# A change to a kernel

A Trainium2 kernel in raw Bass. Each change is traced through the code before it is run; then its result is given, and at the end why.

## The inputs

From the reference program:

~~~python
kernel_name = 'mk_pixart_resid_d1_seqx_r4_2f8f26'
~~~

The reference program's inputs, by name, type and shape:

~~~text
x: float32 [2, 1024, 256]
ctx_1024: float32 [2, 154, 256]
condB_tau: float32 [2]
fside_BxS2_0: float32 [2, 154]
L0_xcond_Wq: float32 [256, 256]
L0_xcond_bq: float32 [256]
L0_xcond_Wk: float32 [256, 256]
L0_xcond_bk: float32 [256]
L0_xcond_Wv: float32 [256, 256]
L0_xcond_bv: float32 [256]
L0_xcond_Wo: float32 [256, 256]
L0_xcond_bo: float32 [256]
L0_ffn_router_w: float32 [256, 8]
L0_ffn_router_b: float32 [8]
L0_ffn_w1: float32 [8, 256, 2048]
L0_ffn_b1: float32 [8, 2048]
L0_ffn_w2: float32 [8, 1024, 256]
L0_ffn_b2: float32 [8, 256]
~~~

## The kernel

This version passes the check below. Parts that the changes do not touch are left out, as marked.

~~~python
from contextlib import ExitStack
import numpy as np
import concourse.bass as bass
from concourse import mybir
ALU = mybir.AluOpType
ACT = mybir.ActivationFunctionType
AX_X = mybir.AxisListType.X
F32 = mybir.dt.float32
BF16 = mybir.dt.bfloat16
I32 = mybir.dt.int32
U32 = mybir.dt.uint32
P = 128
BATCH, SEQ, DIM = 2, 1024, 256
HEADS, HDIM = 16, 16
CTX = 154
CTX_PAD = 160
HEAD_ROWS = 128
REST = CTX - HEAD_ROWS
EXPERTS, HIDDEN = 8, 1024
EPS = 1e-5
SCALE = HDIM ** -0.5
TOKENS = BATCH * SEQ
TILES = TOKENS // P
CHUNK = 512
CHUNKS = TOKENS // CHUNK
TPC = CHUNK // P
KD = DIM // P
GROUPS = HEADS // 4
SLOT_TILES = TOKENS // P + EXPERTS - 1
QUARTERS = 4
HQ = HIDDEN // QUARTERS
# ... lines 32 to 39 stand in the diff
HEADS_PER_BANK = BANK // CTX
SCORE_BANKS = -(-HEADS // HEADS_PER_BANK)
UNITS_PER_GROUP = 5
UNITS = GROUPS * UNITS_PER_GROUP
EXPERT_W = KD * 2 * HQ + KH * DIM
EARLY_EXPERTS = 2
MAX_AT = 0
# ... lines 47 to 53 stand in the diff
RING = 3
def constants():
    p = np.arange(P)
    parts = {
# ... lines 58 to 65 left out
        "one8": np.ones((P, EXPERTS)),
        "spare_row": TOKENS + np.stack([np.tile(p[:, None], (1, SLOT_TILES)),
# ... lines 68 to 71 left out
    at, spans = 0, {}
# ... lines 73 to 76 left out
CONSTANTS, SPANS = constants()
def build(nc, x, ctx_t, tau, delta, wq, bq, wk, bk, wv, bv, wo, bo, rw, rb, weights, b1, b2, const, ones, minus_ones, out,
          q_parts, k_parts, d_parts, rows):
    ctx = ExitStack()
    early = ExitStack()
    with ctx:
        def sb(name, shape, dt=F32, stack=ctx):
            return stack.enter_context(nc.sbuf_tensor(name, shape, dt))
        def bank(name):
            return ctx.enter_context(nc.psum_tensor(name, [P, BANK], F32))
        def sem(name):
            return ctx.enter_context(nc.semaphore(name))
        consts = sb("consts", [P, CONSTANTS.shape[1]])
        slot_row = sb("slot_row", [P, 2, SLOT_TILES], U32)
        tile_expert = sb("tile_expert", [1, SLOT_TILES], I32)
        def const_of(name):
            return consts[:, SPANS[name][0]:SPANS[name][1]]
        ident = const_of("ident")
        ident_b = sb("ident_b", [P, P], BF16)[:, :]
        b1_sb = sb("b1_sb", [P, QUARTERS * EXPERTS, HIDDEN_BLOCKS])
        sb("first_experts", [P, EARLY_EXPERTS * EXPERT_W], stack=early)
        q_stack = sb("q_stack", [P, 3, HEADS, CHUNK], BF16, early)
        xn = sb("xn", [P, 2, TPC, DIM], stack=early)
        xn_t = sb("xn_t", [P, KD, CHUNK], stack=early)
        q_split = sb("q_split", [P, KD, 3, CHUNK], BF16, early)
        q_rest = sb("q_rest", [P, KD, CHUNK], stack=early)
# ... lines 103 to 108 stand in the diff
        max_split = sb("max_split", [P, TPC, 3, HEADS], BF16, early)
        max_t = sb("max_t", [P, 2, CHUNK], BF16, early)
        v_main = sb("v_main", [P, BATCH, HEADS, 32], stack=early)
        v_rest = sb("v_rest", [P, BATCH, GROUPS, 4, 32], stack=early)
        probs = sb("probs", [P, PROBS, CHUNK], stack=early)
        x_sb = sb("x_sb", [P, TILES, DIM], stack=early)
        attn_t = sb("attn_t", [P, 2, GROUPS, CHUNK], stack=early)
        inverse = sb("inverse", [P, TPC, HEADS], stack=early)
        attn = sb("attn", [P, TPC, DIM], stack=early)
        attn_nt = sb("attn_nt", [P, TPC, KD, P], stack=early)
        row_buf = sb("row_buf", [P, TPC, 2 * DIM], stack=early)
        x2n_t = sb("x2n_t", [P, TPC, KD, P], stack=early)
        bo_sb = sb("bo_sb", [P, DIM], stack=early)
        wo_sb = sb("wo_sb", [P, KD, DIM], stack=early)
        rw_sb = sb("rw_sb", [P, KD, EXPERTS], stack=early)
        rb_sb = sb("rb_sb", [P, EXPERTS], stack=early)
        bq_sb = sb("bq_sb", [P, KD], stack=early)
        bk_sb = sb("bk_sb", [P, KD], stack=early)
# ... lines 127 to 143 left out
        v_tmp = sb("v_tmp", [P, BATCH, 2, DIM], stack=setup)
        ctx_sb = sb("ctx_sb", [P, KD, BATCH, CTX_PAD], stack=setup)
        k_full = sb("k_full", [P, BATCH, KD, CTX_PAD], stack=setup)
        k_rest = sb("k_rest", [P, BATCH, KD, CTX_PAD], stack=setup)
        k_split = sb("k_split", [P, BATCH, KD, 3, CTX_PAD], BF16, setup)
        delta_sb = sb("delta_sb", [BATCH, CTX], stack=setup)
# ... lines 150 to 180 left out
        hidden = sb("hidden", [P, RING, HIDDEN_BLOCKS, P])
        gate = sb("gate", [P, RING, KH, P])
        act_ut = sb("act_ut", [P, RING, KH, P])
        y_acc = sb("y_acc", [P, SLOT_TILES, DIM])
        slot_xt = sb("slot_xt", [P, SLOT_TILES, KD, P])
# ... lines 186 to 191 stand in the diff
        s_k_inputs = sem("s_k_inputs")
        s_v_inputs = sem("s_v_inputs")
        s_out_weights = sem("s_out_weights")
        s_delta = sem("s_delta")
# ... lines 196 to 207 stand in the diff
        s_out = sem("s_out")
        warm_ready = sem("warm_ready")
# ... lines 210 to 215 stand in the diff
        v_ready = sem("v_ready")
        v_copied = sem("v_copied")
# ... lines 218 to 230 left out
        o_turned = sem("o_turned")
        on_turned = sem("on_turned")
# ... lines 233 to 238 stand in the diff
        max_parts = sem("max_parts")
        mt_ready = sem("mt_ready")
# ... lines 241 to 269 left out
        def stack_slot(c):
            return (c + 2) % 3
        def out_ps(t):
            n = t % TPC if t >= TILES - TPC else 0
            return (work_ps, score_ps, st_ps, o_ps)[n]
# ... lines 275 to 281 left out
        STEPS = SCORE_BANKS * TPC
        SCHEDULE = [(c, i) for c in range(-1, CHUNKS) for i in range(STEPS)] + [(CHUNKS, 0), (CHUNKS, 1)]
        def due(c, i, step):
            chunk, n = divmod(STEPS * (c - 1) + i - step, STEPS)
            return [TPC * chunk + n // OUT_PERIOD] if 0 <= chunk < CHUNKS - 1 and n in range(0, TPC * OUT_PERIOD, OUT_PERIOD) else []
        def score_bank(c, i):
            return (score_ps + st_ps)[i % 4] if c == 0 else score_ps[i % 2]
# ... lines 289 to 370 stand in the diff
                    sp.wait_ge(st_ready, UNITS * c)
                    sp.wait_ge(max_loaded, 16 * CHUNKS)
# ... lines 373 to 376 left out
            sp.wait_ge(st_ready, UNITS * CHUNKS)
# ... lines 378 to 380 left out
            sp.wait_ge(pv_done, UNITS * CHUNKS)
            sp.dma_start(b2_sb[:, :, :].rearrange("p e n -> p (e n)"),
                         b2.rearrange("(o n) -> o n", o=1).to_broadcast([P, EXPERTS * DIM])).then_inc(s_biases, 16)
# ... lines 384 to 395 left out
        def _(pool):
            pool.memset(row_buf[:, 0, :], 0.0).then_inc(pool_ready, 1)
            pool.memset(minus_half[:, :], -0.5).then_inc(pool_ready, 1)
            pool.memset(k_stack[0:STACK, :, :, CTX:CTX_PAD], 0.0).then_inc(pool_ready, 1)
            pool.memset(v_main[:, :, :, :], 0.0).then_inc(pool_ready, 1)
            pool.memset(v_rest[:, :, :, :, :], 0.0).then_inc(pool_ready, 1)
            def power(var, rstd, mv, t0, n, signal):
                pool.tensor_scalar(var[:, t0:t0 + n], mv[:, t0:t0 + n, 1], EPS, None, ALU.add).then_inc(pool_step, 1)
                count[0] += 1
                pool.wait_ge(pool_step, count[0])
                pool.tensor_tensor(rstd[:, t0:t0 + n], var[:, t0:t0 + n], minus_half[:, 0:n],
                                   ALU.pow).then_inc(signal, 1)
            count = [0]
            def power1(c):
                pool.wait_ge(ln1_stats, c + 1)
                if c == 0:
                    pool.wait_ge(pool_ready, 2)
                power(var1, rstd1, mv1, TPC * c, TPC, rstd1_done)
            def add_bo(c):
                pool.wait_ge(ln1_done, c + 1)
                if c == 0:
                    pool.wait_ge(s_out_weights, 64)
                at = x_sb[:, TPC * c:TPC * (c + 1), :]
                pool.tensor_tensor(at, at, bo_sb[:, :].rearrange("p (o n) -> p o n", o=1).to_broadcast([P, TPC, DIM]),
# ... lines 420 to 423 left out
            power1(0)
            power1(1)
            pool.wait_ge(s_v_inputs, 32)
            pool.wait_ge(s_consts, 16)
            pool.wait_ge(pool_ready, 5)
            mask = const_of("rest_rows")
            wide = mask.rearrange("p (o j q) -> p o j q", o=1, q=1).to_broadcast([P, GROUPS, 4, HDIM])
            for b in range(BATCH):
                pool.wait_ge(v_copied, 2 * b + 1)
                pool.tensor_tensor(v_main[:, b, :, 0:HDIM], v_tmp[:, b, 0, :].rearrange("p (h d) -> p h d", d=HDIM),
                                   bv_sb[:, :].rearrange("p (h d) -> p h d", d=HDIM), ALU.add).then_inc(v_done, 1)
                pool.wait_ge(v_copied, 2 * b + 2)
                pool.tensor_tensor(v_tmp[:, b, 1, :], v_tmp[:, b, 1, :], bv_sb[:, :], ALU.add).then_inc(v_biased, 1)
                pool.wait_ge(v_biased, b + 1)
                pool.tensor_tensor(v_rest[:, b, :, :, 0:HDIM],
                                   v_tmp[:, b, 1, :].rearrange("p (g j d) -> p g j d", g=GROUPS, j=4), wide,
                                   ALU.mult).then_inc(v_done, 1)
# ... lines 441 to 456 stand in the diff
                power2(t)
            pool.wait_ge(routed, 2)
            pool.wait_ge(zeros_stored, 16)
            for n in range(TPC):
                pool.wait_ge(rows_stored[n], 16 * CHUNKS)
            def gather(j):
# ... lines 463 to 465 left out
                pool.indirect_dma_start(slot_in[:, j % GATHERS, :], None, rows,
# ... lines 467 to 469 left out
            pool.wait_ge(s_biases, 32)
# ... lines 471 to 483 left out
        @block.tensor
        def _(pe):
# ... lines 486 to 497 stand in the diff
                        ins = pe.transpose(work_ps[k][:, P * t:P * (t + 1)], xn[:, c % 2, t, P * k:P * (k + 1)], ident)
                    ins.then_inc(xt_ready, 1)
# ... lines 500 to 529 stand in the diff
                ins.then_inc(score_ready, 1)
            def turn_max(c):
                pe.wait_ge(max_parts, c + 1)
# ... lines 533 to 539 stand in the diff
                                       max_split[:, t, :, :].rearrange("p w h -> p (w h)"), ident_b)
                ins.then_inc(mt_ready, 1)
            def scores_t(c, u):
# ... lines 543 to 548 stand in the diff
                    pe.wait_ge(probs_ready, n - 1)
                g, j = u // UNITS_PER_GROUP, u % UNITS_PER_GROUP - 1
                if j < 0:
                    for j in range(4):
                        ins = pe.matmul(st_ps[n % 2][32 * j:32 * j + 32, :],
                                        k_stack[0:STACK_T, c // 2, 4 * g + j, HEAD_ROWS:CTX_PAD],
                                        q_stack[0:STACK_T, stack_slot(c), 4 * g + j, :], start=True, stop=True)
                else:
                    ins = pe.matmul(st_ps[n % 2][:, :], k_stack[0:STACK_T, c // 2, 4 * g + j, 0:HEAD_ROWS],
                                    q_stack[0:STACK_T, stack_slot(c), 4 * g + j, :], start=True, stop=True)
# ... lines 559 to 575 left out
            def turn_o(t):
# ... lines 577 to 582 left out
                if c == CHUNKS - 1:
                    pe.wait_ge(max_done, STEPS * CHUNKS)
                    pe.wait_ge(probs_ready, UNITS * CHUNKS)
                pe.wait_ge(q_rest_done, KD * CHUNKS)
# ... lines 587 to 590 left out
            def turn_on(t):
# ... lines 592 to 596 left out
                pe.wait_ge(mt_copied, min(t // TPC + 2, CHUNKS))
# ... lines 598 to 600 left out
            def project_out(t):
# ... lines 602 to 604 left out
                if t == 0:
                    pe.wait_ge(s_out_weights, 64)
# ... lines 607 to 610 left out
            def turn_x2(t):
# ... lines 612 to 614 left out
                for k in range(KD):
                    ins = pe.transpose(out_ps(t)[1][:, P * k:P * (k + 1)], row_buf[:, t % TPC, P * k:P * (k + 1)], ident)
                ins.then_inc(x2t_ready, 1)
            def route(t):
# ... lines 619 to 625 left out
                    pe.wait_ge(x2_done, t + 1)
                for k in range(KD):
# ... lines 628 to 646 stand in the diff
                                    start=(k == 0), stop=(k == KD - 1))
# ... lines 648 to 660 stand in the diff
                for chunk, unit in unit_due(c, i, 0):
                    scores_t(chunk, unit)
                for chunk, unit in unit_due(c, i, 1):
                    if unit % UNITS_PER_GROUP == 0:
                        values_rest(chunk, unit // UNITS_PER_GROUP)
                    if unit % UNITS_PER_GROUP == UNITS_PER_GROUP - 1:
                        values(chunk, unit // UNITS_PER_GROUP)
                if 0 <= c < CHUNKS and i == MAX_AT:
                    turn_max(c)
                for at, step in ((ROUTE, route), (TURN_O, turn_o), (PROJECT, project_out), (TURN_X2, turn_x2),
                                 (TURN_ON, turn_on)):
                    for t in due(c, i, at):
# ... lines 673 to 678 left out
            pe.matmul(score_ps[0][:, 0:TILES * EXPERTS], upper_b[:, :], hot, start=True, stop=True).then_inc(count_ready, 1)
            pe.matmul(score_ps[1][:, 0:TILES * EXPERTS], ones_b[:, :], hot, start=True, stop=True).then_inc(count_ready, 1)
# ... lines 681 to 703 left out
            def down(n, j, buffer):
                slot_used(y_added, pe, n, j)
                pe.wait_ge(u_ready, n + 1)
                for k in range(KH):
                    at = KD * 2 * HQ + k * DIM
# ... lines 709 to 736 left out
        def _(act):
            def copy_xt(c):
                for k in range(KD):
# ... lines 740 to 742 left out
                    act.activation(xn_t[:, k, :], work_ps[k][:, :], ACT.Copy).then_inc(xt_copied, 1)
            def q_highs(c):
                if c == 0:
# ... lines 746 to 753 stand in the diff
                act.wait_ge(mt_ready, c + 1)
                if c >= 2:
                    act.wait_ge(max_loaded, 16 * (c - 1))
                act.activation(max_t[0:3 * HEADS, c % 2, :], work_ps[1][0:3 * HEADS, 0:CHUNK // 2].bitcast(BF16),
                               ACT.Copy).then_inc(mt_copied, 1)
            def load_max(c):
                act.wait_ge(mt_copied, c + 1)
                act.dma_start(q_stack[STACK:STACK_T, stack_slot(c), :, :],
                              max_t[0:3 * HEADS, c % 2, :]).then_inc(max_loaded, 16)
            def exps(c, u):
# ... lines 764 to 767 left out
                act.activation(probs[:, n % PROBS, :], st_ps[n % 2][:, :], ACT.Exp, scale=SCALE).then_inc(probs_ready, 1)
            def copy_o(c, g):
# ... lines 770 to 773 left out
                act.activation(attn_t[:, c % 2, g, :], o_ps[group % 2][:, :], ACT.Copy).then_inc(o_copied, 1)
            def copy_on(t):
# ... lines 776 to 778 left out
                act.activation(attn_nt[:, t % TPC, :, :].rearrange("p k n -> p (k n)"), out_ps(t)[1][:, 0:DIM],
                               ACT.Copy).then_inc(on_copied, 1)
            def copy_x2(t):
                act.wait_ge(x2t_ready, t + 1)
                if t >= TPC:
# ... lines 784 to 797 stand in the diff
                for t in due(c, i, COPY_X2):
                    copy_x2(t)
# ... lines 800 to 808 stand in the diff
                for chunk, unit in unit_due(c, i, 1):
                    if unit % UNITS_PER_GROUP == UNITS_PER_GROUP - 1:
                        copy_o(chunk, unit // UNITS_PER_GROUP)
# ... lines 812 to 814 left out
            def copy_in(j):
                act.wait_ge(xin_ready, j + 1)
                act.activation(slot_xt[:, j, :, :].rearrange("p k n -> p (k n)"), xin_ps[j % 2][:, 0:DIM],
                               ACT.Copy).then_inc(xin_copied, 1)
            def move_w1(n, j, buffer):
                slot_used(h_ready, act, n, j)
                act.activation(w1_now[:, j % RING, :, :].rearrange("p k n -> p (k n)"),
                               w_sb[:, bass.ds(buffer + experts[j], 1), 0:KD * 2 * HQ].rearrange("p o n -> p (o n)"),
                               ACT.Copy).then_inc(w1_moved, 1)
# ... lines 824 to 858 left out
        def _(dve):
            count = [0]
            def step(ins):
                ins.then_inc(dve_step, 1)
                count[0] += 1
            def settle():
                dve.wait_ge(dve_step, count[0])
            def split3(full, rest, high, mid, low, signal):
# ... lines 867 to 873 left out
                dve.tensor_tensor(low, rest, mid, ALU.subtract).then_inc(signal, 1)
            def stats1_of(c):
                dve.wait_ge(s_x[c], 16)
                for t in range(TPC * c, TPC * (c + 1)):
                    step(dve.bn_stats(stats1[:, t, :], x_sb[:, t, :]))
                settle()
                for t in range(TPC * c, TPC * (c + 1)):
                    ins = dve.bn_aggr(mv1[:, t, :], stats1[:, t, :])
                ins.then_inc(ln1_stats, 1)
            def norm1(c):
                dve.wait_ge(rstd1_done, c + 1)
                if c >= 2:
                    dve.wait_ge(xt_ready, KD * (c - 1))
                for t in range(TPC):
                    n = TPC * c + t
                    ins = dve.tensor_scalar(xn[:, c % 2, t, :], x_sb[:, n, :], mv1[:, n, 0:1], rstd1[:, n:n + 1],
                                            ALU.subtract, ALU.mult)
                ins.then_inc(ln1_done, 1)
            def rest_of_q(c):
                for m in range(KD):
# ... lines 894 to 904 stand in the diff
                    step(dve.tensor_scalar(k_full[:, b, m, :], ps[m][:, 0:CTX_PAD], bk_sb[:, m:m + 1], tau_sb[:, b:b + 1],
                                           ALU.add, ALU.mult))
                split3(k_full[:, b, :, :], k_rest[:, b, :, :], k_split[:, b, :, 0, :], k_split[:, b, :, 1, :],
# ... lines 908 to 926 stand in the diff
            step(dve.memset(ones_b[:, :], 1.0))
# ... lines 928 to 935 stand in the diff
                                  ALU.max).then_inc(max_done, 1)
            def split_max(c):
# ... lines 938 to 942 left out
            def normalise(t):
                dve.wait_ge(o_turned, t + 1)
                o = out_ps(t)[0][:, :].rearrange("p (h n) -> p h n", n=32)
                step(dve.reciprocal(inverse[:, t % TPC, :], o[:, :, HDIM]))
                settle()
                if t >= TPC:
                    dve.wait_ge(on_turned, t - TPC + 1)
                dve.tensor_tensor(attn[:, t % TPC, :].rearrange("p (h d) -> p h d", d=HDIM), o[:, :, 0:HDIM],
                                  inverse[:, t % TPC, :].rearrange("p (h o) -> p h o", o=1).to_broadcast([P, HEADS, HDIM]),
                                  ALU.mult).then_inc(on_ready, 1)
            def residual(t):
                dve.wait_ge(proj_ready, t + 1)
                if t == 0:
                    dve.wait_ge(zeros_stored, 16)
# ... lines 957 to 960 left out
                dve.tensor_tensor(row_buf[:, t % TPC, DIM:2 * DIM], out_ps(t)[0][:, 0:DIM], x_sb[:, t, :],
                                  ALU.add).then_inc(x2_done, 1)
            def stats2_of(t):
                dve.wait_ge(x2_done, t + 1)
                step(dve.bn_stats(stats2[:, t, :], row_buf[:, t % TPC, DIM:2 * DIM]))
                settle()
                dve.bn_aggr(mv2[:, t, :], stats2[:, t, :]).then_inc(ln2_stats, 1)
            def norm2(t):
                dve.wait_ge(rstd2_done, t + 1)
                dve.tensor_scalar(row_buf[:, t % TPC, 0:DIM], row_buf[:, t % TPC, DIM:2 * DIM], mv2[:, t, 0:1],
                                  rstd2[:, t:t + 1], ALU.subtract, ALU.mult).then_inc(ln2_done, 1)
            def logits_of(t):
                dve.wait_ge(logits_ready, t + 1)
                if t == 0:
# ... lines 975 to 981 stand in the diff
                        do(t)
                if c + 1 < CHUNKS:
                    maxes(c + 1, i)
                    if i == STEPS - 1:
# ... lines 986 to 995 stand in the diff
            def wide_e(ap):
                return ap.rearrange("p (t o) -> p t o", o=1).to_broadcast([P, TILES, EXPERTS])
            def row_e(ap):
                return ap.rearrange("p (o e) -> p o e", o=1).to_broadcast([P, TILES, EXPERTS])
            dve.wait_ge(logits_done, TILES)
            step(dve.tensor_reduce(best[:, :], logits[:, :, :], AX_X, ALU.max))
            settle()
            step(dve.tensor_tensor(key[:, :, :], logits[:, :, :], wide_e(best[:, :]), ALU.is_equal))
            settle()
            step(dve.tensor_tensor(key[:, :, :], key[:, :, :], row_e(const_of("first_expert")), ALU.mult))
            settle()
            step(dve.tensor_reduce(best[:, :], key[:, :, :], AX_X, ALU.max))
            settle()
# ... lines 1009 to 1079 left out
            def bias(n, j, first):
# ... lines 1081 to 1083 left out
                dve.tensor_tensor(hidden[:, j % RING, :, :], h_ps[j % RING][:, :].rearrange("p (m n) -> p m n", n=P),
                                  b1_now.to_broadcast([P, HIDDEN_BLOCKS, P]), ALU.add).then_inc(biased, 1)
# ... lines 1086 to 1095 left out
            dve.wait_ge(s_biases, 32)
# ... lines 1097 to 1106 left out
            with dve.Fori(1, QUARTERS, 1) as q:
                first = dve.snap(q * EXPERTS)
# ... lines 1109 to 1119 left out
def kernel(**inputs):
# ... lines 1121 to 1127 left out
    arrays = {
# ... lines 1129 to 1142 left out
        "minus_ones": np.tile(np.where(np.arange(CTX_PAD) < CTX, -1.0, 0.0).astype(mybir.dt.np(BF16)),
# ... lines 1144 to 1152 left out
    args.append(nc.dram_tensor("q_parts", (CHUNKS, DIM, 3, CHUNK), BF16).ap())
    args.append(nc.dram_tensor("k_parts", (BATCH, DIM, 3, CTX_PAD), BF16).ap())
    args.append(nc.dram_tensor("d_parts", (BATCH, 3, CTX), BF16).ap())
    args.append(nc.dram_tensor("rows", (TOKENS + P, 2 * DIM), F32).ap())
# ... lines 1157 to 1159 left out
~~~

## The check

Each version is built for the chip and then run in the instruction-level simulator with its race detector on. The run must end, and the outputs must be finite and agree with the reference within bounds. A version can fail by a data race, a semaphore race, a deadlock, NaN or inf, wrong values, a read of memory that it has not written, or a refusal by the build. The simulator fills memory that was never written with NaN and refuses most reads of bytes that still belong to an earlier tile.

## Change 1, to the kernel above

~~~diff
--- before.py
+++ after.py
@@ -32,8 +32,8 @@
 KH = HQ // P
 HIDDEN_BLOCKS = 2 * KH
 BANK = 512
-Q_PARTS = (0, 0, 1, 1, 0, 2)
-K_PARTS = (0, 1, 0, 1, 2, 0)
+Q_PARTS = (0, 0, 0, 1, 1, 2)
+K_PARTS = (0, 1, 2, 0, 1, 0)
 SPLIT = len(Q_PARTS) * HDIM
 STACK = SPLIT + 3
 STACK_T = STACK + 3
@@ -47,7 +47,13 @@
 UNIT_AT = 5
 OUT_PERIOD = 4
 TURN_O, NORMALISE, TURN_ON, COPY_ON, PROJECT, RESIDUAL, NORM2, TURN_X2, COPY_X2, ROUTE, LOGITS = 2, 3, 4, 5, 5, 6, 8, 10, 11, 12, 13
-Q_AT = {2: (-1, 17), 3: (0, 18)}
+STATS1_AT = {2: (0, 2), 3: (0, 9)}
+NORM1_AT = {2: (0, 4), 3: (0, 11)}
+TURN_X_AT = {2: (0, 6), 3: (0, 13)}
+PROJECT_Q_AT = {1: (-1, 3), 2: (0, 7), 3: (0, 14)}
+SPLIT_Q_AT = {1: (-1, 8), 2: (0, 9), 3: (0, 16)}
+HALF = HEADS // KD
+PAIRS = len(Q_PARTS)
 PROBS = 6
 WARM_UPS = 20
 GATHERS = 4
@@ -103,6 +109,8 @@
         k_stack = sb("k_stack", [P, BATCH, HEADS, CTX_PAD], BF16, early)
         wq_sb = sb("wq_sb", [P, KD, DIM], stack=early)
         wk_sb = sb("wk_sb", [P, KD, DIM], stack=early)
+        wq_by_digit = sb("wq_by_digit", [P, KD, DIM], stack=early)
+        wk_by_digit = sb("wk_by_digit", [P, KD, DIM], stack=early)
         wv_sb = sb("wv_sb", [P, KD, DIM], stack=early)
         row_max = sb("row_max", [P, 2, TPC, HEADS], stack=early)
         max_rest = sb("max_rest", [P, TPC, HEADS], stack=early)
@@ -186,6 +194,7 @@
         banks = [bank(f"bank{n}") for n in range(8)]
         score_ps, st_ps, o_ps, work_ps = banks[0:2], banks[2:4], banks[4:6], banks[6:8]
         h_ps, y_ps, xin_ps = banks[0:3], banks[3:6], banks[6:8]
+        s_ident = sem("s_ident")
         s_consts = sem("s_consts")
         s_x = [sem(f"s_x{c}") for c in range(CHUNKS)]
         s_q_weights = sem("s_q_weights")
@@ -196,12 +205,12 @@
         s_biases = sem("s_biases")
         s_quarter = [sem(f"s_quarter{q}") for q in range(QUARTERS)]
         quarter_ready = sem("quarter_ready")
-        k_stored = [sem(f"k_stored{b}") for b in range(BATCH)]
         d_stored = sem("d_stored")
+        ones_first = sem("ones_first")
         ones_loaded = sem("ones_loaded")
+        minus_loaded = sem("minus_loaded")
         k_loaded = [sem(f"k_loaded{b}") for b in range(BATCH)]
-        q_stored = sem("q_stored")
-        q_loaded = [sem(f"q_loaded{c}") for c in range(CHUNKS)]
+        q_loaded = [[sem(f"q_loaded{c}_{m}") for m in range(KD)] for c in range(CHUNKS)]
         rows_stored = [sem(f"rows_stored{n}") for n in range(TPC)]
         zeros_stored = sem("zeros_stored")
         gathered = [sem(f"gathered{n}") for n in range(GATHERS)]
@@ -210,6 +219,8 @@
         pool_ready = sem("pool_ready")
         dve_step = sem("dve_step")
         pool_step = sem("pool_step")
+        wk_ready = sem("wk_ready")
+        wq_ready = sem("wq_ready")
         k_ready = sem("k_ready")
         k_split_done = sem("k_split_done")
         d_split_done = sem("d_split_done")
@@ -233,6 +244,7 @@
         on_copied = sem("on_copied")
         q_high = sem("q_high")
         q_rest_done = sem("q_rest_done")
+        q_mid = sem("q_mid")
         q_low = sem("q_low")
         score_ready = sem("score_ready")
         max_done = sem("max_done")
@@ -289,82 +301,86 @@
         def unit_due(c, i, lag):
             chunk, unit = divmod(STEPS * c + i - UNIT_AT - lag, STEPS)
             return [(chunk, unit)] if 0 <= chunk < CHUNKS and unit < UNITS else []
-        def q_due(c, i, step):
-            return [chunk for chunk, at in Q_AT.items() if (c, i) == (at[0], at[1] + step)]
+        def q_due(c, i, table):
+            return [chunk for chunk, at in table.items() if (c, i) == at]
+        def score_step(i):
+            bank_of, t = divmod(i, TPC)
+            first = HEADS_PER_BANK * bank_of
+            return t, first, min(HEADS_PER_BANK, HEADS - first)
+        def by_digit(w, m):
+            return w[:, :, P * m:P * (m + 1)].rearrange("p k (h d) -> p k d h", d=HDIM)
         @block.sync
         def _(sp):
-            sp.dma_start(x_sb[:, 0:TPC, :], x[0:CHUNK, :].rearrange("(t p) d -> p t d", p=P)).then_inc(s_x[0], 16)
-            sp.dma_start(consts[:, :], const).then_inc(s_consts, 16)
-            sp.dma_start(wq_sb[:, :, :], wq.rearrange("(k p) n -> p k n", p=P)).then_inc(s_q_weights, 16)
-            sp.dma_start(bq_sb[:, :], bq).then_inc(s_q_weights, 16)
+            def load_x(c):
+                sp.dma_start(x_sb[:, TPC * c:TPC * (c + 1), :],
+                             x[CHUNK * c:CHUNK * (c + 1), :].rearrange("(t p) d -> p t d", p=P)).then_inc(s_x[c], 16)
+            load_x(0)
+            sp.dma_start(consts[:, 0:P], const[:, 0:P]).then_inc(s_ident, 16)
             for dst, src in ((ctx_sb[:, :, :, :].rearrange("p k b s -> p (k b) s"), ctx_t),
                              (wk_sb[:, :, :], wk.rearrange("(k p) n -> p k n", p=P)),
-                             (bk_sb[:, :], bk),
+                             (bk_sb[:, :], bk.rearrange("(h d) m -> d h m", d=HDIM)),
                              (tau_sb[:, :], tau.rearrange("(o b) -> o b", o=1).to_broadcast([P, BATCH]))):
                 sp.dma_start(dst, src).then_inc(s_k_inputs, 16)
-            sp.dma_start(delta_sb[:, :], delta).then_inc(s_delta, 16)
+            load_x(1)
             sp.dma_start(wv_sb[:, :, :], wv.rearrange("(k p) n -> p k n", p=P)).then_inc(s_v_inputs, 16)
             sp.dma_start(bv_sb[:, :], bv.rearrange("(o n) -> o n", o=1).to_broadcast([P, DIM])).then_inc(s_v_inputs, 16)
-            for c in range(1, CHUNKS):
-                sp.dma_start(x_sb[:, TPC * c:TPC * (c + 1), :],
-                             x[CHUNK * c:CHUNK * (c + 1), :].rearrange("(t p) d -> p t d", p=P)).then_inc(s_x[c], 16)
-            sp.dma_start(wo_sb[:, :, :], wo.rearrange("(k p) n -> p k n", p=P)).then_inc(s_out_weights, 16)
-            sp.dma_start(bo_sb[:, :], bo.rearrange("(o n) -> o n", o=1).to_broadcast([P, DIM])).then_inc(s_out_weights, 16)
-            sp.dma_start(rw_sb[:, :, :], rw.rearrange("(k p) n -> p k n", p=P)).then_inc(s_out_weights, 16)
-            sp.dma_start(rb_sb[:, :], rb.rearrange("(o n) -> o n", o=1).to_broadcast([P, EXPERTS])).then_inc(s_out_weights, 16)
-            sp.dma_start(b1_sb[:, :, :], b1.rearrange("p (e m) -> p e m", m=HIDDEN_BLOCKS)).then_inc(s_biases, 16)
-            for n in range(3):
-                sp.dma_start(q_stack[SPLIT:STACK, n, :, :].rearrange("p h s -> p (h s)"), ones).then_inc(ones_loaded, 16)
-            sp.dma_start(k_stack[STACK:STACK_T, :, :, :].rearrange("p b h s -> p (b h s)"),
-                         minus_ones).then_inc(ones_loaded, 16)
-            sp.wait_ge(pool_ready, 1)
-            sp.dma_start(rows[TOKENS:TOKENS + P, :], row_buf[:, 0, :]).then_inc(zeros_stored, 16)
-            def store_q(c):
-                sp.wait_ge(q_low, c + 1)
-                sp.dma_start(q_parts[c].rearrange("(m p) w s -> p m (w s)", p=P),
-                             q_split[:, :, :, :].rearrange("p m w s -> p m (w s)")).then_inc(q_stored, 16)
+            sp.dma_start(consts[:, P:], const[:, P:]).then_inc(s_consts, 16)
             def load_q(c):
-                sp.wait_ge(q_stored, 16 * (c + 1))
                 if c >= 3:
                     sp.wait_ge(st_ready, UNITS * (c - 2))
-                for n, part in enumerate(Q_PARTS):
-                    src = q_parts[c][:, part, :].rearrange("(h d) s -> d h s", d=HDIM)
-                    sp.dma_start(q_stack[HDIM * n:HDIM * (n + 1), stack_slot(c), :, :], src).then_inc(q_loaded[c], 16)
-            def store_k(b):
+                for m in range(KD):
+                    for n, part in enumerate(Q_PARTS):
+                        if n == 0:
+                            sp.wait_ge(q_high, KD * c + m + 1)
+                        if n == Q_PARTS.index(1):
+                            sp.wait_ge(q_mid, KD * c + m + 1)
+                        if n == Q_PARTS.index(2):
+                            sp.wait_ge(q_low, KD * c + m + 1)
+                        sp.dma_start(q_stack[n:SPLIT:PAIRS, stack_slot(c), HALF * m:HALF * (m + 1), :],
+                                     q_split[:, m, part, :]).then_inc(q_loaded[c][m], 16)
+            def load_k(b):
                 sp.wait_ge(k_split_done, b + 1)
-                sp.dma_start(k_parts[b].rearrange("(m p) w s -> p m (w s)", p=P),
-                             k_split[:, b, :, :, :].rearrange("p m w s -> p m (w s)")).then_inc(k_stored[b], 16)
-            def load_k(b):
+                for m in range(KD):
+                    for n, part in enumerate(K_PARTS):
+                        sp.dma_start(k_stack[n:SPLIT:PAIRS, b, HALF * m:HALF * (m + 1), 0:CTX],
+                                     k_split[:, b, m, part, 0:CTX]).then_inc(k_loaded[b], 16)
+            def load_d(b):
                 src = d_parts[b].rearrange("w (o s) -> w o s", o=1).to_broadcast([3, HEADS, CTX])
                 sp.dma_start(k_stack[SPLIT:STACK, b, :, 0:CTX], src).then_inc(k_loaded[b], 16)
-                sp.wait_ge(k_stored[b], 16)
-                for n, part in enumerate(K_PARTS):
-                    src = k_parts[b][:, part, 0:CTX].rearrange("(h d) s -> d h s", d=HDIM)
-                    sp.dma_start(k_stack[HDIM * n:HDIM * (n + 1), b, :, 0:CTX], src).then_inc(k_loaded[b], 16)
             def store_rows(t):
                 sp.wait_ge(ln2_done, t + 1)
                 sp.dma_start(rows[P * t:P * (t + 1), :], row_buf[:, t % TPC, :]).then_inc(rows_stored[t % TPC], 16)
             def load_experts(q, first, last):
                 for e in range(first, last):
                     sp.dma_start(w_sb[:, (q % 2) * EXPERTS + e, :], weights[q, :, e, :]).then_inc(s_quarter[q], 16)
-            store_q(0)
             sp.wait_ge(d_split_done, 1)
             sp.dma_start(d_parts.rearrange("b w s -> b (w s)"),
                          delta_split[:, :, :].rearrange("b w s -> b (w s)")).then_inc(d_stored, 16)
-            store_k(0)
-            load_q(0)
-            sp.wait_ge(d_stored, 16)
             sp.wait_ge(pool_ready, 3)
             load_k(0)
-            store_q(1)
+            sp.wait_ge(d_stored, 16)
+            load_d(0)
+            load_q(0)
+            load_d(1)
+            load_k(1)
             load_q(1)
-            store_k(1)
-            load_k(1)
+            load_x(2)
+            load_x(3)
+            sp.dma_start(k_stack[STACK:STACK_T, :, :, :].rearrange("p b h s -> p (b h s)"),
+                         minus_ones).then_inc(minus_loaded, 16)
+            for n in range(2):
+                sp.dma_start(q_stack[SPLIT:STACK, n, :, :].rearrange("p h s -> p (h s)"), ones).then_inc(ones_loaded, 16)
+            sp.dma_start(wo_sb[:, :, :], wo.rearrange("(k p) n -> p k n", p=P)).then_inc(s_out_weights, 16)
+            sp.dma_start(bo_sb[:, :], bo.rearrange("(o n) -> o n", o=1).to_broadcast([P, DIM])).then_inc(s_out_weights, 16)
+            sp.dma_start(rw_sb[:, :, :], rw.rearrange("(k p) n -> p k n", p=P)).then_inc(s_out_weights, 16)
+            sp.dma_start(rb_sb[:, :], rb.rearrange("(o n) -> o n", o=1).to_broadcast([P, EXPERTS])).then_inc(s_out_weights, 16)
+            sp.dma_start(b1_sb[:, :, :], b1.rearrange("p (e m) -> p e m", m=HIDDEN_BLOCKS)).then_inc(s_biases, 16)
+            sp.wait_ge(pool_ready, 1)
+            sp.dma_start(rows[TOKENS:TOKENS + P, :], row_buf[:, 0, :]).then_inc(zeros_stored, 16)
             for c in range(-1, CHUNKS):
-                for chunk, at in Q_AT.items():
-                    if at[0] == c:
-                        store_q(chunk)
-                        load_q(chunk)
+                if c == 0:
+                    load_q(2)
+                    load_q(3)
                 if c == -1:
                     load_experts(0, 0, EARLY_EXPERTS)
                 if c == CHUNKS - 1:
@@ -441,16 +457,15 @@
                 pool.tensor_copy(v_rest[:, b, :, :, HDIM],
                                  mask.rearrange("p (o j) -> p o j", o=1).to_broadcast([P, GROUPS, 4])).then_inc(v_done, 1)
             pool.memset(v_main[:, :, :, HDIM:HDIM + 1], 1.0).then_inc(v_done, 1)
-            power1(2)
             for c, i in SCHEDULE:
                 for t in due(c, i, RESIDUAL):
                     power2(t)
-                if c == 0 and i == 8:
-                    power1(3)
+                for chunk in q_due(c, i, STATS1_AT):
+                    power1(chunk)
                 if c == -1 and i == 12:
                     add_bo(0)
                     add_bo(1)
-                if c == 0 and i == 12:
+                if c == 0 and i == 13:
                     add_bo(2)
                     add_bo(3)
             for t in range(TILES - TPC, TILES):
@@ -486,12 +501,11 @@
             pe.wait_ge(warm_ready, 1)
             for _ in range(WARM_UPS):
                 pe.matmul(st_ps[0][:, :], warm[:, 0:P], warm[:, :], start=True, stop=True)
-            pe.wait_ge(s_consts, 16)
             def turn_x(c):
                 pe.wait_ge(ln1_done, c + 1)
                 if c >= 1:
                     pe.wait_ge(q_rest_done, KD * c)
-                if c == 3:
+                if c == 2:
                     pe.wait_ge(mt_copied, 1)
                 for k in range(KD):
                     for t in range(TPC):
@@ -500,30 +514,33 @@
             def project_q(c):
                 pe.wait_ge(xt_copied, KD * (c + 1))
                 if c == 0:
-                    pe.wait_ge(s_q_weights, 32)
+                    pe.wait_ge(wq_ready, KD)
                 for m in range(KD):
                     for k in range(KD):
-                        ins = pe.matmul(work_ps[m][:, :], wq_sb[:, k, P * m:P * (m + 1)], xn_t[:, k, :],
+                        ins = pe.matmul(work_ps[m][:, :], wq_by_digit[:, k, P * m:P * (m + 1)], xn_t[:, k, :],
                                         start=(k == 0), stop=(k == KD - 1))
                     ins.then_inc(q_ready, 1)
             def scores(c, i):
                 n = STEPS * c + i
                 if n == 0:
                     pe.wait_ge(pool_ready, 5)
-                    pe.wait_ge(ones_loaded, 64)
-                    pe.wait_ge(k_split_done, 1)
+                    pe.wait_ge(ones_first, 16)
+                if c == 1 and i == 0:
+                    pe.wait_ge(ones_loaded, 32)
                 if i == 0 and c in (0, 2):
-                    pe.wait_ge(k_loaded[c // 2], 16 * (len(K_PARTS) + 1))
+                    pe.wait_ge(k_loaded[c // 2], 16 * (KD * PAIRS + 1))
                 if i == 0:
-                    pe.wait_ge(q_loaded[c], 16 * len(Q_PARTS))
+                    pe.wait_ge(q_loaded[c][0], 16 * PAIRS)
+                if i == HALF // HEADS_PER_BANK * TPC:
+                    pe.wait_ge(q_loaded[c][1], 16 * PAIRS)
                 if n == 2:
                     pe.wait_ge(v_copied, 2 * BATCH)
                 if c == 0 and n >= 4:
                     pe.wait_ge(max_done, n - 3)
                 if c > 0:
                     pe.wait_ge(max_done, n - 1)
-                t, first = i // SCORE_BANKS, HEADS_PER_BANK * (i % SCORE_BANKS)
-                for h in range(first, min(first + HEADS_PER_BANK, HEADS)):
+                t, first, heads = score_step(i)
+                for h in range(first, first + heads):
                     at = CTX * (h - first)
                     ins = pe.matmul(score_bank(c, i)[:, at:at + CTX], q_stack[0:STACK, stack_slot(c), h, P * t:P * (t + 1)],
                                     k_stack[0:STACK, c // 2, h, 0:CTX], start=True, stop=True)
@@ -533,7 +550,7 @@
                 pe.wait_ge(ident_ready, 1)
                 if c >= 2:
                     pe.wait_ge(x2t_copied, TPC * (c - 1))
-                pe.wait_ge(q_rest_done, KD * (CHUNKS if c >= 1 else 3))
+                pe.wait_ge(q_rest_done, KD * (CHUNKS if c >= 1 else 2))
                 turned = work_ps[1][0:3 * HEADS, 0:CHUNK // 2].bitcast(BF16)
                 for t in range(TPC):
                     ins = pe.transpose(turned[:, P * t:P * (t + 1)],
@@ -543,6 +560,7 @@
                 n = UNITS * c + u
                 if n == 0:
                     pe.wait_ge(v_done, 3 * BATCH + 1)
+                    pe.wait_ge(minus_loaded, 16)
                 if u == 0:
                     pe.wait_ge(max_loaded, 16 * (c + 1))
                 if n >= 2:
@@ -628,19 +646,19 @@
                     ins = pe.matmul(out_ps(t)[0][:, 0:EXPERTS], x2n_t[:, t % TPC, k, :], rw_sb[:, k, :],
                                     start=(k == 0), stop=(k == KD - 1))
                 ins.then_inc(logits_ready, 1)
+            def project_k(b, ps):
+                for m in range(KD):
+                    for k in range(KD):
+                        ins = pe.matmul(ps[m][:, 0:CTX_PAD], wk_by_digit[:, k, P * m:P * (m + 1)], ctx_sb[:, k, b, :],
+                                        start=(k == 0), stop=(k == KD - 1))
+                    ins.then_inc(k_ready, 1)
+            pe.wait_ge(wk_ready, KD)
+            project_k(0, score_ps)
+            pe.wait_ge(s_ident, 16)
             turn_x(0)
             project_q(0)
-            pe.wait_ge(s_k_inputs, 64)
-            for b, ps in enumerate((score_ps, o_ps)):
-                for m in range(KD):
-                    for k in range(KD):
-                        ins = pe.matmul(ps[m][:, 0:CTX_PAD], wk_sb[:, k, P * m:P * (m + 1)], ctx_sb[:, k, b, :],
-                                        start=(k == 0), stop=(k == KD - 1))
-                    ins.then_inc(k_ready, 1)
-            turn_x(1)
-            project_q(1)
+            project_k(1, o_ps)
             pe.wait_ge(s_v_inputs, 32)
-            pe.wait_ge(k_split_done, BATCH)
             for b in range(BATCH):
                 for k in range(KD):
                     ins = pe.matmul(st_ps[b][:, 0:DIM], ctx_sb[:, k, b, 0:HEAD_ROWS], wv_sb[:, k, :],
@@ -648,13 +666,15 @@
                 ins.then_inc(v_ready, 1)
                 for j in range(4):
                     for k in range(KD):
-                        ins = pe.matmul(o_ps[b][32 * j:32 * j + 32, 0:DIM], ctx_sb[:, k, b, HEAD_ROWS:CTX_PAD],
+                        ins = pe.matmul(st_ps[b][32 * j:32 * j + 32, DIM:2 * DIM], ctx_sb[:, k, b, HEAD_ROWS:CTX_PAD],
                                         wv_sb[:, k, :], start=(k == 0), stop=(k == KD - 1))
                 ins.then_inc(v_ready, 1)
+            turn_x(1)
+            pe.wait_ge(k_split_done, 1)
             for c, i in SCHEDULE:
-                for chunk in q_due(c, i, 0):
+                for chunk in q_due(c, i, TURN_X_AT):
                     turn_x(chunk)
-                for chunk in q_due(c, i, 1):
+                for chunk in q_due(c, i, PROJECT_Q_AT):
                     project_q(chunk)
                 if c + 1 < CHUNKS:
                     scores(c + 1, i)
@@ -746,8 +766,8 @@
                     act.wait_ge(s_q_weights, 32)
                 for m in range(KD):
                     act.wait_ge(q_ready, KD * c + m + 1)
-                    if c >= 1 and m == 0:
-                        act.wait_ge(q_stored, 16 * c)
+                    if c >= 1:
+                        act.wait_ge(q_loaded[c - 1][m], 16 * PAIRS)
                     act.activation(q_split[:, m, 0, :], work_ps[m][:, :], ACT.Identity,
                                    bias=bq_sb[:, m:m + 1]).then_inc(q_high, 1)
             def copy_max(c):
@@ -784,14 +804,25 @@
                     act.wait_ge(logits_ready, t - TPC + 1)
                 act.activation(x2n_t[:, t % TPC, :, :].rearrange("p k n -> p (k n)"), out_ps(t)[1][:, 0:DIM],
                                ACT.Copy).then_inc(x2t_copied, 1)
+            act.dma_start(wq_sb[:, :, :], wq.rearrange("(k p) n -> p k n", p=P)).then_inc(s_q_weights, 16)
+            act.dma_start(bq_sb[:, :], bq.rearrange("(h d) m -> d h m", d=HDIM)).then_inc(s_q_weights, 16)
+            act.dma_start(delta_sb[:, :], delta).then_inc(s_delta, 16)
+            act.dma_start(q_stack[SPLIT:STACK, stack_slot(0), :, :].rearrange("p h s -> p (h s)"),
+                          ones).then_inc(ones_first, 16)
+            for loaded, count, w, turned, done in ((s_k_inputs, 64, wk_sb, wk_by_digit, wk_ready),
+                                                   (s_q_weights, 32, wq_sb, wq_by_digit, wq_ready)):
+                act.wait_ge(loaded, count)
+                for m in range(KD):
+                    act.activation(turned[:, :, P * m:P * (m + 1)].rearrange("p k (d h) -> p k d h", h=HALF),
+                                   by_digit(w, m), ACT.Copy).then_inc(done, 1)
             copy_xt(0)
             q_highs(0)
+            for b in range(BATCH):
+                for part in range(2):
+                    act.wait_ge(v_ready, 2 * b + part + 1)
+                    act.activation(v_tmp[:, b, part, :], st_ps[b][:, DIM * part:DIM * (part + 1)],
+                                   ACT.Copy).then_inc(v_copied, 1)
             copy_xt(1)
-            q_highs(1)
-            for b in range(BATCH):
-                for ps, dst in ((st_ps, v_tmp[:, b, 0, :]), (o_ps, v_tmp[:, b, 1, :])):
-                    act.wait_ge(v_ready, 2 * b + (1 if ps is st_ps else 2))
-                    act.activation(dst, ps[b][:, 0:DIM], ACT.Copy).then_inc(v_copied, 1)
             for c, i in SCHEDULE:
                 for t in due(c, i, COPY_ON):
                     copy_on(t)
@@ -800,9 +831,9 @@
                 if 0 <= c < CHUNKS and i == MAX_AT + 1:
                     copy_max(c)
                     load_max(c)
-                for chunk in q_due(c, i, 0):
+                for chunk in q_due(c, i, TURN_X_AT):
                     copy_xt(chunk)
-                for chunk in q_due(c, i, 1):
+                for chunk in q_due(c, i, PROJECT_Q_AT):
                     q_highs(chunk)
                 for chunk, unit in unit_due(c, i, 0):
                     exps(chunk, unit)
@@ -894,11 +925,11 @@
                     dve.wait_ge(q_high, KD * c + m + 1)
                     dve.scalar_tensor_tensor(q_rest[:, m, :], work_ps[m][:, :], bq_sb[:, m:m + 1], q_split[:, m, 0, :],
                                              ALU.add, ALU.subtract).then_inc(q_rest_done, 1)
-                dve.wait_ge(q_rest_done, KD * (c + 1))
-                step(dve.tensor_copy(q_split[:, :, 1, :], q_rest[:, :, :]))
-                settle()
-                dve.tensor_tensor(q_split[:, :, 2, :], q_rest[:, :, :], q_split[:, :, 1, :],
-                                  ALU.subtract).then_inc(q_low, 1)
+                    dve.wait_ge(q_rest_done, KD * c + m + 1)
+                    dve.tensor_copy(q_split[:, m, 1, :], q_rest[:, m, :]).then_inc(q_mid, 1)
+                    dve.wait_ge(q_mid, KD * c + m + 1)
+                    dve.tensor_tensor(q_split[:, m, 2, :], q_rest[:, m, :], q_split[:, m, 1, :],
+                                      ALU.subtract).then_inc(q_low, 1)
             def split_k(b, ps):
                 for m in range(KD):
                     dve.wait_ge(k_ready, KD * b + m + 1)
@@ -908,19 +939,18 @@
                        k_split[:, b, :, 2, :], k_split_done)
             dve.memset(warm[:, :], 0.0).then_inc(warm_ready, 1)
             stats1_of(0)
-            norm1(0)
             dve.wait_ge(s_delta, 16)
             split3(delta_sb[:, :], delta_rest[:, :], delta_split[:, 0, :], delta_split[:, 1, :], delta_split[:, 2, :],
                    d_split_done)
-            stats1_of(1)
-            norm1(1)
-            rest_of_q(0)
+            norm1(0)
             dve.wait_ge(s_k_inputs, 64)
             split_k(0, score_ps)
+            stats1_of(1)
+            dve.wait_ge(s_q_weights, 32)
+            rest_of_q(0)
+            norm1(1)
             split_k(1, o_ps)
-            rest_of_q(1)
-            stats1_of(2)
-            norm1(2)
+            dve.wait_ge(s_ident, 16)
             dve.wait_ge(s_consts, 16)
             dve.tensor_copy(ident_b, ident).then_inc(ident_ready, 1)
             step(dve.tensor_copy(upper_b[:, :], const_of("upper")))
@@ -928,8 +958,7 @@
             step(dve.tensor_copy(lanes_b[:, :], const_of("slot_in_tile")))
             def maxes(c, i):
                 n = STEPS * c + i
-                t, first = i // SCORE_BANKS, HEADS_PER_BANK * (i % SCORE_BANKS)
-                k = min(HEADS_PER_BANK, HEADS - first)
+                t, first, k = score_step(i)
                 dve.wait_ge(score_ready, n + 1)
                 dve.tensor_reduce(row_max[:, c % 2, t, first:first + k],
                                   score_bank(c, i)[:, 0:k * CTX].rearrange("p (h s) -> p h s", s=CTX), AX_X,
@@ -975,7 +1004,7 @@
                     dve.wait_ge(s_out_weights, 64)
                 dve.tensor_tensor(logits[:, t, :], out_ps(t)[0][:, 0:EXPERTS], rb_sb[:, :], ALU.add).then_inc(logits_done, 1)
             for c, i in SCHEDULE:
-                for chunk in q_due(c, i, 2):
+                for chunk in q_due(c, i, SPLIT_Q_AT):
                     rest_of_q(chunk)
                 for at, do in ((LOGITS, logits_of), (NORMALISE, normalise), (RESIDUAL, residual), (NORM2, norm2)):
                     for t in due(c, i, at):
@@ -986,10 +1015,10 @@
                         split_max(c + 1)
                 for t in due(c, i, RESIDUAL):
                     stats2_of(t)
-                if i == 8 and c == 0:
-                    stats1_of(3)
-                if i == 10 and c == 0:
-                    norm1(3)
+                for chunk in q_due(c, i, STATS1_AT):
+                    stats1_of(chunk)
+                for chunk in q_due(c, i, NORM1_AT):
+                    norm1(chunk)
             for do in (normalise, residual, stats2_of, norm2, logits_of):
                 for t in range(TILES - TPC, TILES):
                     do(t)
~~~

### Trace

1. Hunks, in order.
 - Constants: `Q_PARTS`/`K_PARTS` are reordered; `Q_AT` becomes five tables; `HALF` = 8 and `PAIRS` = 6 are added.
 - SBUF: `wq_by_digit`, `wk_by_digit`, 2 KiB per partition each.
 - Semaphores: `s_ident`, `ones_first`, `minus_loaded`, `wk_ready`, `wq_ready`, `q_mid` are new; `q_loaded` is split by m; `k_stored`, `q_stored` are removed.
 - SP: the DRAM round trip for q and k goes; direct SBUF to SBUF DMAs go into strided partitions of `q_stack`/`k_stack`; loads are reordered.
 - Pool: `power1(2)`, `power1(3)` and the second `add_bo` pair move.
 - PE: digit weights are used, `project_k` moves first, scores go bank by bank, the second V result moves from `o_ps[b]` to `st_ps[b][..., DIM:2*DIM]`, and `k_split_done` waits move.
 - ACT: four loads are issued here, the weights are turned, `v_tmp` copies come from `st_ps`.
 - DVE: `rest_of_q` goes by m, the setup is reordered, `maxes` uses `score_step`.

2. Digit layout. `by_digit` reads column h*16+d of half m and writes it at d*8+h, so projected partition 8d+h holds head 8m+h, digit d. The bias is loaded through `"(h d) m -> d h m"`, the same order. `q_stack[n:SPLIT:PAIRS, ...]` with SPLIT = 96 names n, n+6, ..., n+90: 16 partitions by 8 heads by 512, which is 128 rows taken in (d, h) order. Key rows land on the same n+6d. The six part pairs are (0,0), (0,1), (0,2), (1,0), (1,1), (2,0), the old set reordered, so the contraction keeps its value. Source and destination have equal element counts but different shapes; the builder's treatment is not printed, and the printed lines give no refusal.

3. Are counts right? `k_loaded[b]`: 12 DMAs from `load_k` plus one from `load_d` is 13, and `16 * (KD * PAIRS + 1)` = 208. `q_loaded[c][m]` gets 6, so 96. Both waits ask for the full sum, which the Trainium skill's DMA page requires. `ones_first` covers slot 2 (chunk 0); `ones_loaded` at 32 covers slots 0 and 1 before chunk 1. The match is exact.

4. Score order: STEPS = 24. `score_step(7)` is bank 1, t 3, heads 3 to 5; `score_step(8)` is bank 2, t 0, heads 6 to 8, the first use of head 8. The wait on `q_loaded[c][1]` sits at `HALF // HEADS_PER_BANK * TPC` = 8. Step 23 takes head 15 and t 3, then `split_max` runs. PE and DVE share the helper, so banks and columns agree.

5. `q_split` reuse: can chunk 1's high part overwrite chunk 0 under a DMA? `q_highs(1)` runs `act.wait_ge(q_loaded[c - 1][m], 16 * PAIRS)` first, and the mid and low writes follow `q_high`. Chunk 3 into slot 2 waits `st_ready` >= 20, after the final `scores_t` of chunk 0. These writes are ordered.

6. Could the setup lock? DVE does `norm1(0)`, `split_k(0)`, `rest_of_q(0)`, `norm1(1)`, `split_k(1)`. PE does `project_k(0)`, `turn_x(0)`, `project_q(0)`, `project_k(1)`, V, `turn_x(1)`. `rest_of_q(0)` needs `q_high`, from ACT after `project_q(0)`; `turn_x(1)` needs `ln1_done` 2, later on DVE, which waits only on PE work already past. `project_q(1)` at (-1,3) lets ACT wait on `q_loaded[0][1]`, fed by `q_low` 2. Chunk 2 turns at (0,6) after `mt_copied` 1, produced at (0,1). No cycle appears.

7. Added bytes total 4096 per partition in the early stack. Several allocations are left out, so no total can be formed and nothing is concluded from space. Late buffers aliasing the shifted early ones depend on omitted lines too.

8. V results and banks. PE for b = 0 writes `st_ps[b][:, 0:DIM]` with two matmuls, then `ins.then_inc(v_ready, 1)` makes it 1. The next PE instructions are `pe.matmul(st_ps[b][32 * j:32 * j + 32, DIM:2 * DIM], ...)`, eight of them for j 0 to 3, then `v_ready` 2. Columns 0 to 255 and 256 to 511 of fp32 are bytes 0 to 1023 and 1024 to 2047 of the same 2 KiB bank; the partitions cover all four quadrants.

9. ACT's reader: `act.wait_ge(v_ready, 2 * b + part + 1)`; for b = 0, part 0 that is 1. It then reads `st_ps[0][:, 0:256]` over all partitions. Does anything hold the eight remaining PE writes to bank `st_ps[0]` until that read ends? Between the two matmul groups there is no `wait_ge` on PE. The next PE wait on `v_copied` is in `scores` at n == 2, after all of V. So the read and the writes are unordered in one bank and the same quadrants. In the old code part 1 went to `o_ps[b]`, another bank, and the overlap was harmless.

10. Do the disjoint columns save it? The Trainium skill's PSUM page says a TensorE write against a ScalarE read of one bank and quadrant collides even at disjoint columns, and that the hardware does not arbitrate. For b = 1 the same pair occurs on `st_ps[1]` with `v_ready` 3. Is ACT perhaps always late? It runs `q_highs(0)` beforehand, whose input `q_ready` PE raises before `project_k(1)`, but being late is timing, not an order; even a late read of part 0 has no edge after the PE writes, because the value 1 suffices.

11. Accumulation in that bank: the second group's `start=True` clears bits, not data, and part 0's group has stopped, so the values themselves would survive. The fault is the conflict alone.

12. Remaining places. `project_k(1, o_ps)` no longer shares with V, so dropping `k_split_done` >= BATCH before V is sound. Score steps 2 and 3 into `st_ps` wait `v_copied` 4. `score_ps` at step 0 follows `k_split_done` 1. `minus_loaded` precedes the first `scores_t`; partitions 99 to 101 are disjoint from Pool's memset of 0 to 98.

13. Weighing: the layout, counts and waits for q and k hold as printed. The V change leaves ScalarE reading a bank TensorE may still be writing, with no ordering edge, for both batches. The forecast is a PSUM bank conflict reported as a data race; the residual doubts are shape-mismatched DMA acceptance and whether the detector works by bank.

Verdict before the run: it fails with a data race (chance of passing: 24 in 100).

### Result

The version failed with a data race.

~~~text
PsumBankConflict: PSUM bank conflict (core 0): Activation READ(bank2) and the earlier PE WRITE(bank2) both use PSUM bank 2, partitions 0-31, and nothing orders them: the earlier instruction is PE instruction #44 and engine Activation is only synchronized with PE instructions through #42.
Prior Instruction I-1032 :  PE Matmult out=[dt.float32@bank2_set+256:[[512, 32], [1, 256]]] in=[dt.float32@wv_sb_set+256:[[512, 128], [1, 256]], dt.float32@ctx_sb_set+448:[[640, 128], [1, 32]]] start_tensor_calc=False stop_tensor_calc=True tile_size=(128, 32) tile_position=(0, 0) 
Current Instruction I-3980 : ACT Activation wait:S[v_ready]>=1 out=[dt.float32@v_tmp_set:[[1024, 128], [1, 256]]] in=[dt.float32@bank2_set:[[512, 128], [1, 256]], 0, 1, 0] func=ActivationFunctionType.Copy  update:S[v_copied]++1
~~~

## Trying a fix

Steps 8 and 9 found it. Bank 2 is `st_ps[0]`; PE #44 is the j = 0, k = 1 matmul into its columns from 256, while `v_ready` >= 1 covers PE only through #42. ACT's read needs the bank's second increment.

~~~diff
--- before.py
+++ after.py
@@ -819,6 +819,6 @@
             q_highs(0)
             for b in range(BATCH):
+                act.wait_ge(v_ready, 2 * (b + 1))
                 for part in range(2):
-                    act.wait_ge(v_ready, 2 * b + part + 1)
                     act.activation(v_tmp[:, b, part, :], st_ps[b][:, DIM * part:DIM * (part + 1)],
                                    ACT.Copy).then_inc(v_copied, 1)
~~~

Both copies of batch b now start after `v_ready` reaches 2 or 4, when every V matmul into `st_ps[b]` has finished; later score writes already wait for `v_copied` 4. PE needs no V copy before it raises these counts, so no new cycle appears, and no bytes are added. The remaining risk is a second fault the first one hid, likely in the strided SBUF DMAs or in buffers placed by left-out lines. Chance of passing: 77 in 100.

The patched version passed the check.

The pass confirms the cause: both copies of a batch now follow the last V matmul into their bank, for b = 0 and b = 1 through one loop. The patch cures the fault with no spare order, though it was not run on a chip. It gives up the overlap of part 0's copy with the eight later matmuls. The first increment of each batch stays, but no printed wait asks for the counts 1 and 3 any more.

## Why change 1 failed

The rule is the checker's, per bank and quadrant, and the Trainium skill's PSUM page agrees: a TensorE write and a ScalarE read in one bank and quadrant collide even at disjoint columns.

In the kernel before the change the early signal stood too, but the second part went to `o_ps[b]`, another bank.

By that page a chip would be harmed whenever the accesses overlap: an error, and mostly wrong data for the reader.

The trace in hindsight. The forecast was right. Step 9 decided it, with step 10 giving the bank rule; step 8 had the eight writes and their half of the bank right.

Step 6 is false where it says DVE "waits only on PE work already past": `norm1(1)` runs `dve.wait_ge(rstd1_done, c + 1)`, raised by Pool, and `rest_of_q(0)` waits on `q_high`, raised by ACT. Its conclusion of no cycle stands.

The patched version keeps the DMAs and buffers of steps 2 and 7, so its pass settles, for this check, step 2's DMA shapes and step 7's space, which the printed lines left open. The message settles step 13's doubt whether the detector works by bank.

To carry over. When a change moves a second matmul result into the free columns of a bank whose first result is already signalled to another engine, check that each later write to that bank and quadrant is ordered against the read: either the signal the reader waits for comes after the write, or the write waits until the read has ended. Disjoint columns do not separate the engines.
